# Moving the far-block decays of the chunk recurrence from GpSimd to the Vector engine, with the matching semaphore waits

A Trainium2 kernel in raw Bass, reviewed for correctness before it was run.

## The reference

~~~python
import numpy as np
import jax
import jax.numpy as jnp
def _softmax(x, axis=-1):
    return jax.nn.softmax(x, axis=axis)
def _gelu(x):
    return jax.nn.gelu(x, approximate=True)
def _silu(x):
    return jax.nn.silu(x)
def _sigmoid(x):
    return jax.nn.sigmoid(x)
def _layernorm(x, axis=-1, eps=1e-05):
    m = jnp.mean(x, axis=axis, keepdims=True)
    v = jnp.var(x, axis=axis, keepdims=True)
    return (x - m) / jnp.sqrt(v + eps)
def _scatter_add(tgt, idx, src, axis=0):
    return tgt.at[idx].add(src)
def _segment_sum(src, seg, n):
    return jax.ops.segment_sum(src, seg, n)
kernel_name = 'mk_prb_d1_jaxref_r8_e60e9e'
def setup_inputs(seed: int=0):
    np.random.seed(seed)
    _w = jnp.asarray
    def _L0_attn_setup():
        import jax, jax.numpy as jnp
        import numpy as np
        from jax import lax
        B, T, D = (2, 128, 256)
        H, DK, DV = (16, 128, 128)
        K_CONV = 4
        def _causal_dwconv(y, w, b):
            yc = y.transpose(0, 2, 1)
            out = lax.conv_general_dilated(yc, w, (1,), [(w.shape[-1] - 1, 0)], feature_group_count=yc.shape[1], dimension_numbers=('NCH', 'OIH', 'NCH'))
            return (out + b[None, :, None]).transpose(0, 2, 1)
        def _recurrence(q, k, v, a, beta):
            def step(S, xs):
                q_t, k_t, v_t, a_t, b_t = xs
                Sk = jnp.einsum('bhvk,bhk->bhv', S, k_t)
                S = a_t[..., None] * S - (b_t[..., None] * (Sk - v_t))[..., None] * k_t[:, :, None, :]
                o_t = jnp.einsum('bhvk,bhk->bhv', S, q_t)
                return (S, o_t)
            tfirst = lambda u: jnp.moveaxis(u, 1, 0)
            S0 = jnp.zeros((q.shape[0], q.shape[2], v.shape[3], q.shape[3]), q.dtype)
            _, o = lax.scan(step, S0, (tfirst(q), tfirst(k), tfirst(v), tfirst(a), tfirst(beta)))
            return jnp.moveaxis(o, 0, 1)
        def _forward(x, Wq, Wk, Wv, Wa, ba, Wb, bb, conv_q_w, conv_q_b, conv_k_w, conv_k_b, conv_v_w, conv_v_b, Wg, ln_g, ln_b, Wo):
            B_, T_, _ = x.shape
            q = jax.nn.silu(_causal_dwconv(x @ Wq.T, conv_q_w, conv_q_b))
            k = jax.nn.silu(_causal_dwconv(x @ Wk.T, conv_k_w, conv_k_b))
            v = jax.nn.silu(_causal_dwconv(x @ Wv.T, conv_v_w, conv_v_b))
            q = q.reshape(B_, T_, H, DK)
            k = k.reshape(B_, T_, H, DK) * DK ** (-0.5)
            v = v.reshape(B_, T_, H, DV)
            a = jax.nn.sigmoid(x @ Wa.T + ba).reshape(B_, T_, H, DV)
            beta = jax.nn.sigmoid(x @ Wb.T + bb)
            o = _recurrence(q, k, v, a, beta)
            mu = o.mean(-1, keepdims=True)
            var = ((o - mu) ** 2).mean(-1, keepdims=True)
            o = (o - mu) * lax.rsqrt(var + 1e-05) * ln_g + ln_b
            g = jax.nn.sigmoid(x @ Wg.T).reshape(B_, T_, H, DV)
            o = (o * g).reshape(B_, T_, H * DV)
            return o @ Wo.T
        key = jax.random.key(seed)
        ks = jax.random.split(key, 12)
        s = 0.02
        w = lambda k, shape: jax.random.normal(k, shape, jnp.float32) * s
        return {'x': jax.random.normal(ks[0], (B, T, D), jnp.float32), 'Wq': w(ks[1], (H * DK, D)), 'Wk': w(ks[2], (H * DK, D)), 'Wv': w(ks[3], (H * DV, D)), 'Wa': w(ks[4], (H * DV, D)), 'ba': jnp.zeros((H * DV,), jnp.float32), 'Wb': w(ks[5], (H, D)), 'bb': jnp.zeros((H,), jnp.float32), 'conv_q_w': w(ks[6], (H * DK, 1, K_CONV)), 'conv_q_b': jnp.zeros((H * DK,), jnp.float32), 'conv_k_w': w(ks[7], (H * DK, 1, K_CONV)), 'conv_k_b': jnp.zeros((H * DK,), jnp.float32), 'conv_v_w': w(ks[8], (H * DV, 1, K_CONV)), 'conv_v_b': jnp.zeros((H * DV,), jnp.float32), 'Wg': w(ks[9], (H * DV, D)), 'ln_g': jnp.ones((DV,), jnp.float32), 'ln_b': jnp.zeros((DV,), jnp.float32), 'Wo': w(ks[10], (D, H * DV))}
    _L0_attn_in = _L0_attn_setup()
    def _L0_ffn_setup():
        import jax, jax.numpy as jnp
        import numpy as np
        B, L, D = (2, 128, 256)
        E, TOP_K, RANK, DFF = (8, 2, 8, 688)
        def _lora(x, A, Bm, scale):
            return x @ A @ Bm * scale
        def _expert_lora(x, A, Bm, w, scale):
            xA = jnp.einsum('bld,edr->bler', x, A)
            xAB = jnp.einsum('bler,erd->bled', xA, Bm) * scale
            return (xAB * w).sum(axis=2)
        key = jax.random.key(seed)
        ks = jax.random.split(key, 18)
        r = lambda k, s, sc: jax.random.normal(k, s, dtype=jnp.float32) * sc
        inv_d = 1.0 / np.sqrt(D)
        inv_f = 1.0 / np.sqrt(DFF)
        return {'x': r(ks[0], (B, L, D), 1.0), 'W_router': r(ks[1], (D, E), inv_d), 'W_gate': r(ks[2], (D, DFF), inv_d), 'W_up': r(ks[3], (D, DFF), inv_d), 'W_down': r(ks[4], (DFF, D), inv_f), 'sA_gate': r(ks[5], (D, RANK), inv_d), 'sB_gate': r(ks[6], (RANK, DFF), 0.02), 'sA_up': r(ks[7], (D, RANK), inv_d), 'sB_up': r(ks[8], (RANK, DFF), 0.02), 'sA_down': r(ks[9], (DFF, RANK), inv_f), 'sB_down': r(ks[10], (RANK, D), 0.02), 'A_gate': r(ks[11], (E, D, RANK), inv_d), 'B_gate': r(ks[12], (E, RANK, DFF), 0.02), 'A_up': r(ks[13], (E, D, RANK), inv_d), 'B_up': r(ks[14], (E, RANK, DFF), 0.02), 'A_down': r(ks[15], (E, DFF, RANK), inv_f), 'B_down': r(ks[16], (E, RANK, D), 0.02), 'expert_bias': jnp.zeros((E,), dtype=jnp.float32)}
    _L0_ffn_in = _L0_ffn_setup()
    _d = {'L0_attn_x': _L0_attn_in['x'], 'L0_attn_Wq': _L0_attn_in['Wq'], 'L0_attn_Wk': _L0_attn_in['Wk'], 'L0_attn_Wv': _L0_attn_in['Wv'], 'L0_attn_Wa': _L0_attn_in['Wa'], 'L0_attn_ba': _L0_attn_in['ba'], 'L0_attn_Wb': _L0_attn_in['Wb'], 'L0_attn_bb': _L0_attn_in['bb'], 'L0_attn_conv_q_w': _L0_attn_in['conv_q_w'], 'L0_attn_conv_q_b': _L0_attn_in['conv_q_b'], 'L0_attn_conv_k_w': _L0_attn_in['conv_k_w'], 'L0_attn_conv_k_b': _L0_attn_in['conv_k_b'], 'L0_attn_conv_v_w': _L0_attn_in['conv_v_w'], 'L0_attn_conv_v_b': _L0_attn_in['conv_v_b'], 'L0_attn_Wg': _L0_attn_in['Wg'], 'L0_attn_ln_g': _L0_attn_in['ln_g'], 'L0_attn_ln_b': _L0_attn_in['ln_b'], 'L0_attn_Wo': _L0_attn_in['Wo'], 'L0_ffn_W_router': _L0_ffn_in['W_router'], 'L0_ffn_W_gate': _L0_ffn_in['W_gate'], 'L0_ffn_W_up': _L0_ffn_in['W_up'], 'L0_ffn_W_down': _L0_ffn_in['W_down'], 'L0_ffn_sA_gate': _L0_ffn_in['sA_gate'], 'L0_ffn_sB_gate': _L0_ffn_in['sB_gate'], 'L0_ffn_sA_up': _L0_ffn_in['sA_up'], 'L0_ffn_sB_up': _L0_ffn_in['sB_up'], 'L0_ffn_sA_down': _L0_ffn_in['sA_down'], 'L0_ffn_sB_down': _L0_ffn_in['sB_down'], 'L0_ffn_A_gate': _L0_ffn_in['A_gate'], 'L0_ffn_B_gate': _L0_ffn_in['B_gate'], 'L0_ffn_A_up': _L0_ffn_in['A_up'], 'L0_ffn_B_up': _L0_ffn_in['B_up'], 'L0_ffn_A_down': _L0_ffn_in['A_down'], 'L0_ffn_B_down': _L0_ffn_in['B_down'], 'L0_ffn_expert_bias': _L0_ffn_in['expert_bias']}
    _x0 = _d['L0_attn_x']
    _d['L0_attn_x'] = jax.random.normal(jax.random.fold_in(jax.random.key(seed), 1), (4, 512, 256), dtype=_x0.dtype)
    del _x0
    return _d
def reference(L0_attn_x, L0_attn_Wq, L0_attn_Wk, L0_attn_Wv, L0_attn_Wa, L0_attn_ba, L0_attn_Wb, L0_attn_bb, L0_attn_conv_q_w, L0_attn_conv_q_b, L0_attn_conv_k_w, L0_attn_conv_k_b, L0_attn_conv_v_w, L0_attn_conv_v_b, L0_attn_Wg, L0_attn_ln_g, L0_attn_ln_b, L0_attn_Wo, L0_ffn_W_router, L0_ffn_W_gate, L0_ffn_W_up, L0_ffn_W_down, L0_ffn_sA_gate, L0_ffn_sB_gate, L0_ffn_sA_up, L0_ffn_sB_up, L0_ffn_sA_down, L0_ffn_sB_down, L0_ffn_A_gate, L0_ffn_B_gate, L0_ffn_A_up, L0_ffn_B_up, L0_ffn_A_down, L0_ffn_B_down, L0_ffn_expert_bias):
    def _L0_attn_ref(x, Wq, Wk, Wv, Wa, ba, Wb, bb, conv_q_w, conv_q_b, conv_k_w, conv_k_b, conv_v_w, conv_v_b, Wg, ln_g, ln_b, Wo):
        import jax, jax.numpy as jnp
        import numpy as np
        from jax import lax
        B, T, D = (2, 128, 256)
        H, DK, DV = (16, 128, 128)
        K_CONV = 4
        def _causal_dwconv(y, w, b):
            yc = y.transpose(0, 2, 1)
            out = lax.conv_general_dilated(yc, w, (1,), [(w.shape[-1] - 1, 0)], feature_group_count=yc.shape[1], dimension_numbers=('NCH', 'OIH', 'NCH'))
            return (out + b[None, :, None]).transpose(0, 2, 1)
        def _recurrence(q, k, v, a, beta):
            def step(S, xs):
                q_t, k_t, v_t, a_t, b_t = xs
                Sk = jnp.einsum('bhvk,bhk->bhv', S, k_t)
                S = a_t[..., None] * S - (b_t[..., None] * (Sk - v_t))[..., None] * k_t[:, :, None, :]
                o_t = jnp.einsum('bhvk,bhk->bhv', S, q_t)
                return (S, o_t)
            tfirst = lambda u: jnp.moveaxis(u, 1, 0)
            S0 = jnp.zeros((q.shape[0], q.shape[2], v.shape[3], q.shape[3]), q.dtype)
            _, o = lax.scan(step, S0, (tfirst(q), tfirst(k), tfirst(v), tfirst(a), tfirst(beta)))
            return jnp.moveaxis(o, 0, 1)
        def _forward(x, Wq, Wk, Wv, Wa, ba, Wb, bb, conv_q_w, conv_q_b, conv_k_w, conv_k_b, conv_v_w, conv_v_b, Wg, ln_g, ln_b, Wo):
            B_, T_, _ = x.shape
            q = jax.nn.silu(_causal_dwconv(x @ Wq.T, conv_q_w, conv_q_b))
            k = jax.nn.silu(_causal_dwconv(x @ Wk.T, conv_k_w, conv_k_b))
            v = jax.nn.silu(_causal_dwconv(x @ Wv.T, conv_v_w, conv_v_b))
            q = q.reshape(B_, T_, H, DK)
            k = k.reshape(B_, T_, H, DK) * DK ** (-0.5)
            v = v.reshape(B_, T_, H, DV)
            a = jax.nn.sigmoid(x @ Wa.T + ba).reshape(B_, T_, H, DV)
            beta = jax.nn.sigmoid(x @ Wb.T + bb)
            o = _recurrence(q, k, v, a, beta)
            mu = o.mean(-1, keepdims=True)
            var = ((o - mu) ** 2).mean(-1, keepdims=True)
            o = (o - mu) * lax.rsqrt(var + 1e-05) * ln_g + ln_b
            g = jax.nn.sigmoid(x @ Wg.T).reshape(B_, T_, H, DV)
            o = (o * g).reshape(B_, T_, H * DV)
            return o @ Wo.T
        return _forward(x, Wq, Wk, Wv, Wa, ba, Wb, bb, conv_q_w, conv_q_b, conv_k_w, conv_k_b, conv_v_w, conv_v_b, Wg, ln_g, ln_b, Wo)
    def _L0_ffn_ref(x, W_router, W_gate, W_up, W_down, sA_gate, sB_gate, sA_up, sB_up, sA_down, sB_down, A_gate, B_gate, A_up, B_up, A_down, B_down, expert_bias):
        import jax, jax.numpy as jnp
        import numpy as np
        B, L, D = (2, 128, 256)
        E, TOP_K, RANK, DFF = (8, 2, 8, 688)
        def _lora(x, A, Bm, scale):
            return x @ A @ Bm * scale
        def _expert_lora(x, A, Bm, w, scale):
            xA = jnp.einsum('bld,edr->bler', x, A)
            xAB = jnp.einsum('bler,erd->bled', xA, Bm) * scale
            return (xAB * w).sum(axis=2)
        scale = 1.0 / RANK
        logits = x @ W_router
        scores = jax.nn.sigmoid(logits)
        biased = scores + expert_bias
        _, topk_idx = jax.lax.top_k(biased, TOP_K)
        topk_scores = jnp.take_along_axis(scores, topk_idx, axis=-1)
        topk_w = topk_scores / (topk_scores.sum(-1, keepdims=True) + 1e-08)
        one_hot = jax.nn.one_hot(topk_idx, E, dtype=x.dtype)
        expert_weights = (one_hot * topk_w[..., None]).sum(axis=2)
        w = expert_weights[..., None]
        gate = x @ W_gate + _lora(x, sA_gate, sB_gate, scale) + _expert_lora(x, A_gate, B_gate, w, scale)
        up = x @ W_up + _lora(x, sA_up, sB_up, scale) + _expert_lora(x, A_up, B_up, w, scale)
        hidden = jax.nn.silu(gate) * up
        out = hidden @ W_down + _lora(hidden, sA_down, sB_down, scale) + _expert_lora(hidden, A_down, B_down, w, scale)
        return out
    x = L0_attn_x
    xn = _layernorm(x, axis=-1)
    x = x + _L0_attn_ref(xn, L0_attn_Wq, L0_attn_Wk, L0_attn_Wv, L0_attn_Wa, L0_attn_ba, L0_attn_Wb, L0_attn_bb, L0_attn_conv_q_w, L0_attn_conv_q_b, L0_attn_conv_k_w, L0_attn_conv_k_b, L0_attn_conv_v_w, L0_attn_conv_v_b, L0_attn_Wg, L0_attn_ln_g, L0_attn_ln_b, L0_attn_Wo) + _L0_ffn_ref(xn, L0_ffn_W_router, L0_ffn_W_gate, L0_ffn_W_up, L0_ffn_W_down, L0_ffn_sA_gate, L0_ffn_sB_gate, L0_ffn_sA_up, L0_ffn_sB_up, L0_ffn_sA_down, L0_ffn_sB_down, L0_ffn_A_gate, L0_ffn_B_gate, L0_ffn_A_up, L0_ffn_B_up, L0_ffn_A_down, L0_ffn_B_down, L0_ffn_expert_bias)
    return x
_drawn_inputs = setup_inputs
def setup_inputs(seed=0):
    import zlib
    import numpy as np
    out = dict(_drawn_inputs(seed))
    spreads = {'L0_attn_ba': (0.0, 0.8),
     'L0_attn_bb': (0.0, 0.8),
     'L0_attn_conv_q_b': (0.0, 0.513),
     'L0_attn_conv_k_b': (0.0, 0.509),
     'L0_attn_conv_v_b': (0.0, 0.509),
     'L0_attn_ln_g': (1.0, 0.6),
     'L0_attn_ln_b': (0.0, 0.1),
     'L0_ffn_expert_bias': (0.0, 0.8)}
    factors = {'L0_attn_Wq': 8.0,
     'L0_attn_Wk': 8.0,
     'L0_attn_Wv': 8.0,
     'L0_attn_Wa': 8.0,
     'L0_attn_Wb': 8.0,
     'L0_attn_conv_q_w': 8.0,
     'L0_attn_conv_k_w': 8.0,
     'L0_attn_conv_v_w': 8.0,
     'L0_attn_Wg': 8.0,
     'L0_ffn_W_router': 8.0,
     'L0_ffn_sA_gate': 8.0,
     'L0_ffn_sB_gate': 8.0,
     'L0_ffn_sA_up': 8.0,
     'L0_ffn_sB_up': 8.0,
     'L0_ffn_sA_down': 8.0,
     'L0_ffn_sB_down': 8.0,
     'L0_ffn_A_gate': 8.0,
     'L0_ffn_B_gate': 8.0,
     'L0_ffn_A_up': 8.0,
     'L0_ffn_B_up': 8.0,
     'L0_ffn_A_down': 8.0,
     'L0_ffn_B_down': 8.0}
    for name, (base, spread) in spreads.items():
        noise = np.random.default_rng([zlib.crc32(name.encode()), seed]).standard_normal(out[name].shape)
        drawn = base * np.exp(spread * noise) if base else spread * noise
        out[name] = jnp.asarray(drawn.astype(out[name].dtype))
    for name, factor in factors.items():
        out[name] = (out[name] * factor).astype(out[name].dtype)
    return out
~~~

## The kernel before

This version passed the check below.

Parts that the change does not touch are left out, as marked.

~~~python
from contextlib import ExitStack
import concourse.bass as bass
from concourse import mybir
F32 = mybir.dt.float32
ALU = mybir.AluOpType
ACT = mybir.ActivationFunctionType
AX = mybir.AxisListType
B, T, D, H, DH = 4, 512, 256, 16, 128
NP = B * H
NT = B * T
KC = 4
HALO = KC - 1
E, R, DFF = 8, 8, 688
LR = E * R + R
NF = (DFF + 127) // 128
FW = (DFF + NF - 1) // NF
FT = [min(FW, DFF - FW * f) for f in range(NF)]
NX = NT // 128
CH = 512
NCH = NT // CH
C = 32
BL = 4
NB = C // BL
NS = T // C
BP = BL * NP
# ... lines 26 to 30 left out
EB0 = WB0 + 2 * H
WR0 = EB0 + E
NSMALL = WR0 + 2 * E
PT_ = 64
NPC = T // PT_
PC = B * PT_
PSC = PT_ // C
NQ = 3 * H // 4
JOBS = [("qkv"[x * 4 // H], 4 * (x % (H // 4)) + h, 1) for x in range(NQ) for h in range(4)] + [("a", 2 * i, 2) for i in range(H // 2)]
NJ = len(JOBS)
A_JOB = 4 * NQ
WSLOT = {"q": 0, "k": 1, "v": 2, "a": 3}
TAPS = KC - 1
LEVEL = [4, 8, 4, 16, 4, 8, 4, 32]
PT_AT = [0, 1, 2, 3, 5, 6, 7, 8]
N_PT = 12
SUB_AT = [16, 17, 19, 20, 24, 25, 27]
N_SUB = 28
NEST_BEFORE = [1, 2, 4, 4, 5, 6, 7]
EXT_BEFORE = [0, 1, 1, 3, 3, 4, 4, 7]
U_AT = [[], [0, 1], [2], [3, 4], [5], [6], [7], []]
ADD_AT = [[], [2, 3], [4, 5], [6, 7, 8, 9], [10, 11], [12, 13], [14, 15], []]
READ_AT = [[], [], [0, 1, 2], [3, 4, 5], [6, 7, 8], [9, 10], [11, 12, 13], [14, 15]]
PREP_AT = [[("g2", 0), ("g2", 1)], [("g0", 1), ("g4", 1)], [("sel", 2), ("sel", 3)], [("g0", 0), ("g4", 0)], [("sel", 0), ("sel", 1)],
           [("gl", 16), ("kt", 0)], [("gl", 8), ("kt", 1)], [("kt", 2), ("kt", 3)]]
KEYS_AT = [None, (4, 1), None, (4, 0), None, (16, 0), (8, 0), None]
IN_LAST = [("g0", 1), ("g4", 1), ("sel", 2), ("sel", 3)]
BY_ACT = ("g2", "sel", "kt")
A_ITEMS = [x for items in PREP_AT for x in items if x[0] in BY_ACT]
D_ITEMS = [x for items in PREP_AT for x in items if x[0] not in BY_ACT]
K_ITEMS = [x for x in KEYS_AT if x]
NA, ND, NK = len(A_ITEMS), len(D_ITEMS), len(K_ITEMS)
A_FIRST, D_FIRST, K_FIRST = 2, 4, 3
def slot_pairs(s):
    u, b = divmod(s, 2)
    return 2 * (u % 2) + b, 4 * (u // 2)
def build(nc, x_tm, wqT, wkT, wvT, waT, wgT, woT, small, w_gate, w_up, w_down, a_gate, b_gate,
          a_up, b_up, a_down, b_down, out):
    def dram(name, shape):
        return nc.dram_tensor(name, shape, F32, kind="Internal").ap()
# ... lines 71 to 79 left out
    with ExitStack() as ctx:
        def sb(name, shape):
            return ctx.enter_context(nc.sbuf_tensor(name, shape, F32))
        def sem(name):
            return ctx.enter_context(nc.semaphore(name))
        SM = sb("SM", [128, NSMALL])
# ... lines 86 to 89 left out
        NARENA = 52512
        arena = sb("arena", [128, NARENA])
        CW = SM[:, CW0:CW0 + 3 * KC * H].rearrange("p (x i h) -> p x i h", x=3, i=KC)
        CB = SM[:, CB0:CB0 + 3 * H].rearrange("p (x h) -> p x h", x=3)
        BA = SM[:, BA0:BA0 + H]
        BB = SM[0:H, BB0:BB0 + 1]
        LNG, LNB = SM[:, LN0:LN0 + 1], SM[:, LN0 + 1:LN0 + 2]
        WB = SM[:, WB0:WB0 + 2 * H].rearrange("p (c h) -> p c h", c=2)
        EB = SM[:, EB0:EB0 + E]
        WR = SM[:, WR0:WR0 + 2 * E].rearrange("p (c e) -> p c e", c=2)
        pos = [0]
        XNT_AT = NARENA - 2 * B * (HALO + T)
        def take(n):
            pos[0] += n
            assert pos[0] <= NARENA
            return arena[:, pos[0] - n:pos[0]]
        XNTf = arena[:, XNT_AT:NARENA]
        XNT = XNTf.rearrange("p (k b n) -> p k b n", k=2, b=B)
# ... lines 108 to 111 left out
        KQST = KQSTf.rearrange("k (l p e t) -> k p l e t", p=NP, e=2, t=BL)
        VST = VSTf.rearrange("v (l p t) -> v p l t", p=NP, t=BL)
        AST = ASTf.rearrange("v (l p t) -> v p l t", p=NP, t=BL)
        PRE = take(2 * 4 * B * (HALO + PT_)).rearrange("p (s h b n) -> p s h b n", s=2, h=4, b=B)
        ACC = take(3 * 4 * PC).rearrange("p (s h b n) -> p s h b n", s=3, h=4, b=B)
        assert pos[0] <= XNT_AT
        pos[0] = 0
        S = take(NP * DH).rearrange("v (p k) -> v p k", p=NP)
        Xf = [take(2 * C * NP)]
        PT32 = take(16 * DH).rearrange("r (g v) -> r g v", g=16)
        KBT = take(16 * DH).rearrange("r (g k) -> r g k", g=16)
        assert pos[0] <= after_w4
        KQ1 = take(2 * C * NP)
        KB = [take(C * NP).rearrange("k (p t) -> k p t", p=NP) for _ in range(2)]
        VAS = take(4 * 3 * BP).rearrange("v (s r p t) -> v s r p t", s=4, r=3, t=BL)
        EX = [take(7 * NP).rearrange("v (r p) -> v r p", r=7) for _ in range(2)]
        GB = take(4 * 16 * NP).rearrange("v (s p x) -> v s p x", s=4, x=16)
        Xf.append(take(2 * C * NP))
        P32, P16, P8, P4 = [take(n * NP).rearrange("v (p t) -> v p t", t=n) for n in (32, 16, 8, 4)]
        PTL = take(8 * DH)
        GL = {n: take(512) for n in (4, 8, 16)}
        G2 = take(16 * 2 * C)
        STR = take(2 * 4 * DH).rearrange("k (s g v) -> k s g v", s=2, g=4)
        TMP = take(6 * NP).rearrange("v (p x) -> v p x", x=6)
        GS = take(2 * 512).rearrange("r (w x) -> r w x", w=2)
        G0 = take(512)
        SEL = take(16 * 32).rearrange("r (s j m) -> r s j m", s=4, j=4)
        SELM = take(24)
        OT = take(BP).rearrange("v (p t) -> v p t", t=BL)
        assert pos[0] <= XNT_AT, (pos[0], XNT_AT)
        KQf = [XNTf[:, 0:2 * C * NP], KQ1]
        KQ = [x.rearrange("k (l p e t) -> k l p e t", p=NP, e=2, t=BL) for x in KQf]
        X = [x.rearrange("v (l p e t) -> v l p e t", p=NP, e=2, t=BL) for x in Xf]
        pos[0] = 0
        WO = take(H * D).rearrange("p (h d) -> p h d", h=H)
        OCf = take(CH * H)
        OC = OCf.rearrange("v (l h b t) -> v h b l t", h=H, b=B, t=BL)
        GATE = take(H * CH).rearrange("p (h n) -> p h n", h=H)
        BASEC = take(4 * D).rearrange("p (q d) -> p q d", q=4)
        SQO = take(2 * CH).rearrange("p (s n) -> p s n", s=2)
        RSTD = take(2 * CH).rearrange("p (s n) -> p s n", s=2)
        NRM = take(2 * CH).rearrange("p (s n) -> p s n", s=2)
        AFF = take(2 * CH).rearrange("p (s n) -> p s n", s=2)
        Z = take(2 * CH).rearrange("p (s n) -> p s n", s=2)
        YT = take(2 * CH).rearrange("p (c n) -> p c n", c=2)
        centre = take(128)
        WGT = take(2 * H * DH).rearrange("p (c n) -> p c n", c=2)
        assert pos[0] <= XNT_AT
        pos[0] = after_w4
        XIN = take(NX * D).rearrange("p (n d) -> p n d", n=NX)
        XNf = take(NX * D)
        XN = XNf.rearrange("p (n d) -> p n d", n=NX)
        GT = XNf[:, 0:NX * 64].rearrange("p (n a b) -> p n a b", n=NX, a=E)
        EQ = XNf[:, 1024:1024 + NX * 64].rearrange("p (n a b) -> p n a b", n=NX, a=E)
        WEXP = XNf[:, 2048:2048 + NX * LR].rearrange("p (n l) -> p n l", n=NX)
        HID = XNf[:, 0:NF * CH].rearrange("p (f t) -> p f t", f=NF)
        WG = take(2 * DFF).rearrange("p (c f) -> p c f", c=2)
        WU = take(2 * DFF).rearrange("p (c f) -> p c f", c=2)
        WD = take(NF * D).rearrange("p (f d) -> p f d", f=NF)
        BG = take(DFF)
        BU = take(DFF)
        AD = take(NF * LR).rearrange("p (f l) -> p f l", f=NF)
        AG = take(2 * LR).rearrange("p (c l) -> p c l", c=2)
        AU = take(2 * LR).rearrange("p (c l) -> p c l", c=2)
        BD = take(D)
        WT = take(NT)
        XAG = take(CH)
        XAU = take(CH)
        SG = take(2 * CH).rearrange("p (s t) -> p s t", s=2)
        SQ = SG.rearrange("p s t -> p (s t)")
        HAD = take(CH)
        BASE = take(2 * D).rearrange("p (s d) -> p s d", s=2)
        ST8 = take(8 * NX).rearrange("p (k n) -> p k n", k=8)
        SC = take(NX * E).rearrange("p (n e) -> p n e", n=NX)
        BI = take(NX * E).rearrange("p (n e) -> p n e", n=NX)
        RK = take(NX * E).rearrange("p (n e) -> p n e", n=NX)
        tri = take(E * E).rearrange("p (e f) -> p e f", e=E)
        BT = take(NT)[0:H, :]
        assert pos[0] <= XNT_AT
        PS = ctx.enter_context(nc.psum_tensor("PS", [128, 8 * 512], F32))
        def bank(i, n=512, k=1):
            return PS[:, 512 * i:512 * i + n * k]
        ld_x = [sem(f"ld_x{c}") for c in range(4)]
        ld_small, ld_ffn, ld_attn = sem("ld_small"), sem("ld_ffn"), sem("ld_attn")
# ... lines 196 to 249 left out
        def _(sp):
# ... lines 251 to 282 left out
            with sp.Fori(0, NPC) as c:
                two = bass.ds(c * PSC, PSC)
                blocks = bass.ds(c * (PSC * NB), PSC * NB)
                sp.wait_ge(kb_stored, c * 16 + 16)
                sp.dma_start(KBST, beta_d[bass.ds(c, 1), :].to_broadcast([128, PSC * NP * C])).then_inc(beta_in, 16)
                sp.wait_ge(silu_done, c * NQ + 3 + 2 * NQ // 3)
                sp.dma_start(kq_d[two].rearrange("s k x -> k s x"), KQSTf.rearrange("k (s x) -> k s x", s=PSC)).then_inc(kq_stored, 16)
# ... lines 290 to 299 left out
            def at(n):
                return slice(n, n + 1) if isinstance(n, int) else bass.ds(n, 1)
            def load_kq(n, c):
                sp.dma_start(KQf[c], kq_d[at(n)].rearrange("s k x -> k (s x)")).then_inc(kq_in[c], 16)
            def load_kb(n, c):
                sp.dma_start(KB[c].rearrange("k p t -> k (p t)"), kb_d[at(n)].rearrange("s k x -> k (s x)")).then_inc(kb_in[c], 16)
                sp.dma_start(EX[c].rearrange("v r p -> v (r p)"), e_d[at(n)].rearrange("s v x -> v (s x)")).then_inc(e_in[c], 16)
            def load_vas(n, m):
                sp.dma_start(VAS[:, m % 4].rearrange("v r p t -> v (r p t)"), vas_d[:, at(n * NB + m)].rearrange("v l r x -> v (l r x)")).then_inc(vas_in[m % 4], 16)
            def load_gb(n, m):
                sp.wait_ge(g_stored[m // 2 % 2], n * 32 + (16 * (m // 4) + 16))
                sp.dma_start(GB[:, m % 4].rearrange("v p x -> v (p x)"), g_d[at(n), 16 * NP * m:16 * NP * (m + 1)].to_broadcast([128, 16 * NP])).then_inc(gb_in[m % 4], 16)
            def store_gs(n, w, item):
                sp.wait_ge(pa_done, item)
# ... lines 314 to 329 left out
            def chunk(n, i, c, nxt, nxt2):
                for m in range(NB):
# ... lines 332 to 334 left out
                    if m < NB - 2:
                        load_gb(n, m + 2)
                    elif nxt:
                        load_gb(n + 1, m + 2 - NB)
                    if m == 4 and nxt:
# ... lines 340 to 345 left out
                    sp.wait_ge(o_ready, n * NB + m + 1)
                    sp.dma_start(o_d[at(n)][:, :, m].rearrange("s v x -> v (s x)"), VAS[:, m % 4, 0].rearrange("v p t -> v (p t)")).then_inc(o_stored[m % 4], 16)
                    if m < 4 or nxt:
                        sp.wait_ge(o_stored[m % 4], n * 32 + (16 * (m // 4) + 16))
                        load_vas(n if m < 4 else n + 1, (m + 4) % NB)
                if nxt2:
                    sp.wait_ge(pa_full, n * NA + A_FIRST + NA)
                    sp.wait_ge(s_scaled, n * 16 + 16)
                    sp.wait_ge(p_ext, n * 7 + 7)
                    sp.wait_ge(nested, n * 7 + 7)
                    load_kb(n + 2, c)
            chunks(sp, chunk)
# ... lines 358 to 378 left out
        def _(pool):
# ... lines 380 to 392 left out
            KBS = KBST.rearrange("k (s p l t) -> k s p l t", s=PSC, p=NP, t=BL)
            A4 = ASTf.rearrange("v (n t) -> v n t", t=BL)
            S4 = SFSTf.rearrange("v (n t) -> v n t", t=BL)
            blk = SFSTf.rearrange("v (s l o p t) -> v s l o p t", s=PSC, o=2, p=NP, t=BL)[:, :, :, :, :, 3]
            ES = EST.rearrange("v (s r p) -> v s r p", s=PSC, r=7)
            with pool.Fori(0, NPC) as c:
# ... lines 399 to 416 left out
                    tt(ES[:, s, 0:4], blk[:, s, :, 0], blk[:, s, :, 1], ALU.mult).then_inc(sf_step, 1)
                pool.wait_ge(sf_step, c * 10 + 6)
                for s in range(PSC):
                    e8 = ES[:, s, 0:4].rearrange("v (i o) p -> v i o p", o=2)
                    tt(ES[:, s, 4:6], e8[:, :, 0], e8[:, :, 1], ALU.mult).then_inc(sf_step, 1)
                pool.wait_ge(sf_step, c * 10 + 8)
                for s in range(PSC):
                    tt(ES[:, s, 6], ES[:, s, 4], ES[:, s, 5], ALU.mult).then_inc(sf_step, 1)
            pool.wait_ge(job_full, NPC * NJ)
            for stored in (kq_stored, kb_stored, v_stored, a_stored, sf_stored, e_stored):
                pool.wait_ge(stored, 16 * NPC + 16)
            for tile in (S, PT32, KBT):
                nc.gpsimd.memset(tile, 0.0).then_inc(zeros, 1)
            for tile in (Xf[0], G2):
                nc.gpsimd.memset(tile, 0.0).then_inc(zeros, 1)
            def chunk(n, i, c, nxt, nxt2):
                d = 1 - c
                Xc = X[c]
                def decay(lo, hi, factor):
                    xs = Xc[:, lo:hi].rearrange("v l p e t -> v l p (e t)")
                    tt(xs, xs, factor.unsqueeze(1).unsqueeze(3).to_broadcast([128, hi - lo, NP, 2 * BL]), ALU.mult).then_inc(nested, 1)
                def block_decay(m):
                    return VAS[:, m % 4, 2, :, 3]
                def outputs(m):
                    k = n * 24 + 3 * m
                    pool.wait_ge(x_sub, n * NB * 3 + (3 * m + 3))
                    tt(OT, Xc[:, m, :, 0, :], GB[:, m % 4, :, 12:16], ALU.mult).then_inc(o_step, 1)
                    ov = VAS[:, m % 4, 0]
                    tt(ov, VAS[:, m % 4, 1], Xc[:, m, :, 1, :], ALU.mult).then_inc(o_step, 1)
                    pool.wait_ge(o_step, k + 2)
                    tt(ov, OT, ov, ALU.subtract).then_inc(o_step, 1)
                    pool.wait_ge(o_step, k + 3)
                    nc.gpsimd.nop().then_inc(o_ready, 1)
                for m in range(NB):
                    if m == 0:
                        pool.wait_ge(e_in[c], i * 16 + 16)
                        pool.wait_ge(vas_in[0], n * 32 + 16)
                        pool.wait_ge(corr_sub, n * N_SUB + 4)
                        decay(1, 2, block_decay(0))
                        pool.wait_ge(corr_sub, n * N_SUB + 12)
                        decay(2, 4, EX[c][:, 0])
                    elif m == 1:
                        pool.wait_ge(corr_sub, n * N_SUB + 16)
                        decay(4, 8, EX[c][:, 4])
                    elif m == 2:
                        pool.wait_ge(vas_in[2], n * 32 + 16)
                        pool.wait_ge(corr_sub, n * N_SUB + SUB_AT[1] + 2)
                        pool.wait_ge(nested, n * 7 + 2)
                        decay(3, 4, block_decay(2))
                    elif m == 4:
                        pool.wait_ge(vas_in[0], n * 32 + 32)
                        pool.wait_ge(corr_sub, n * N_SUB + SUB_AT[3] + 2)
                        pool.wait_ge(nested, n * 7 + 3)
                        decay(5, 6, block_decay(4))
                    elif m == 6:
                        pool.wait_ge(vas_in[2], n * 32 + 32)
                        pool.wait_ge(corr_sub, n * N_SUB + SUB_AT[5] + 2)
                        pool.wait_ge(nested, n * 7 + 6)
                        decay(7, 8, block_decay(6))
                    if m > 0:
                        outputs(m - 1)
                        if m == 4:
                            pool.wait_ge(corr_sub, n * N_SUB + SUB_AT[3] + 4)
                            decay(6, 8, EX[c][:, 2])
                outputs(NB - 1)
            chunks(pool, chunk)
        @block.scalar
        def _(act):
            act.wait_ge(consts, 6)
            for c in range(4):
                act.wait_ge(ln_var, c + 1)
                nc.scalar.activation(ST8[:, 2, 4 * c:4 * c + 4], ST8[:, 1, 4 * c:4 * c + 4], ACT.Sqrt,
                                     bias=eps[:, 0:1], scale=1.0 / D).then_inc(ln_std, 1)
                if c > 0:
                    for k in range(2):
                        act.wait_ge(xnT_psum, 2 * (c - 1) + k + 1)
                        nc.scalar.copy(XNT[:, k, c - 1, HALO:HALO + T], bank(2 * (c - 1) + k)).then_inc(xnT_ready, 1)
            for k in range(2):
                act.wait_ge(xnT_psum, 6 + k + 1)
                nc.scalar.copy(XNT[:, k, 3, HALO:HALO + T], bank(6 + k)).then_inc(xnT_ready, 1)
            act.wait_ge(logits, 1)
            nc.scalar.activation(SC[:, :, :], bank(0, 128).rearrange("p (n e) -> p n e", n=NX), ACT.Sigmoid).then_inc(scores, 1)
            for b in range(B):
# ... lines 500 to 520 left out
            with act.Fori(0, NPC) as c:
                def job(g):
# ... lines 523 to 525 left out
                    if kind == "a":
                        for k in range(nh):
                            h = h0 + k
                            ins = nc.scalar.activation(AST[:, 4 * h:4 * h + 4], bk[:, PC * k:PC * (k + 1)].rearrange("v (b l t) -> v b l t", b=B, t=BL),
                                                       ACT.Sigmoid, bias=BA[:, h:h + 1])
                        ins.then_inc(job_free, 1)
# ... lines 532 to 538 left out
                def silu(x):
# ... lines 540 to 547 left out
                    dst = VST[:, pp] if x >= 2 * NQ // 3 else KQST[:, pp, :, 1 - x // 4, :]
                    nc.scalar.activation(dst, ACC[:, x % 3].rearrange("p h b (l t) -> p (h b) l t", t=BL), ACT.Silu).then_inc(silu_done, 1)
                for x in range(NQ):
                    act.wait_ge(silu_done, c * NQ + x + 1)
# ... lines 552 to 563 left out
            def key_copy(c, L, half):
                kb = KB[c]
                if L == 4:
                    src, dst = kb.rearrange("k p (i o t) -> k i o p t", i=2, t=4)[:, half], PTL.rearrange("k (o p t) -> k o p t", p=NP, t=4)
                elif L == 8:
                    src, dst = kb.rearrange("k p (i o t) -> k i o p t", o=2, t=8)[:, :, 0], PTL.rearrange("k (i p t) -> k i p t", p=NP, t=8)
                else:
                    src, dst = kb[:, :, 0:16], PTL.rearrange("k (p t) -> k p t", t=16)
                nc.scalar.copy(dst, src).then_inc(kc_ready, 1)
            def evac(what, which, bk, count):
                act.wait_ge(pa_full, count)
                src = bank(bk)
                if what == "sel":
                    dst = GS[:, which % 2]
                elif what == "kt":
                    dst = KBT[:, 4 * which:4 * which + 4].rearrange("r g k -> r (g k)")
                else:
# ... lines 581 to 590 left out
            def chunk(n, i, c, nxt, nxt2):
                d = 1 - c
                def decay(s):
                    j, g0 = slot_pairs(s)
                    act.wait_ge(s_updated, n * 16 + s + 1)
                    for gi in range(4):
                        p = 4 * (g0 + gi) + j
                        ins = nc.scalar.mul(S[:, p, :], S[:, p, :], EX[c][:, 6, p:p + 1])
                    ins.then_inc(s_scaled, 1)
                def state_copy(s):
# ... lines 601 to 609 left out
                def corr_copy(m):
                    L = LEVEL[m]
# ... lines 612 to 619 left out
                for m in range(NB):
# ... lines 621 to 623 left out
                    def next_evac():
                        if evacs:
                            x, b = evacs.pop(0)
                            what, w = x
                            if what == "sel" and w >= 2:
                                act.wait_ge(g_stored[w % 2], n * 32 + 16)
                            elif what == "sel":
                                act.wait_ge(g_stored[w % 2], n * 32 + 32)
                            evac(what, w, b, a_item(n, x, nxt))
                    if m == 2:
                        act.wait_ge(e_in[c], i * 16 + 16)
                    if reads:
                        decay(reads[0])
# ... lines 637 to 695 left out
        def _(dve):
            tt = nc.vector.tensor_tensor
            for c in range(4):
# ... lines 699 to 703 left out
                dve.wait_ge(ln_step, 5 * c + 2)
                tt(XN[:, cs, :], XIN[:, cs, :], ST8[:, 3, cs].unsqueeze(2).to_broadcast([128, 4, D]), ALU.add).then_inc(ln_step, 1)
                dve.wait_ge(ln_step, 5 * c + 3)
                tt(SQ.rearrange("p (n d) -> p n d", n=4), XN[:, cs, :], XN[:, cs, :], ALU.mult).then_inc(ln_step, 1)
# ... lines 708 to 711 left out
                dve.wait_ge(ln_step, 5 * c + 5)
                tt(XN[:, cs, :], XN[:, cs, :], ST8[:, 4, cs].unsqueeze(2).to_broadcast([128, 4, D]), ALU.mult).then_inc(xn_ready, 1)
            dve.wait_ge(consts, 8)
            for L in (4, 8, 16):
# ... lines 716 to 719 left out
            def link(ins):
                ins.then_inc(rt_step, 1)
                steps[0] += 1
                dve.wait_ge(rt_step, steps[0])
            link(tt(BI[:, :, :], SC[:, :, :], EB.unsqueeze(1).to_broadcast([128, NX, E]), ALU.add))
            other = BI.unsqueeze(2).to_broadcast([128, NX, E, E])
            own = BI.unsqueeze(3).to_broadcast([128, NX, E, E])
            dve.wait_ge(xnT_ready, 8)
            link(tt(GT, other, own, ALU.is_gt))
            link(tt(EQ, other, own, ALU.is_equal))
            link(tt(EQ, EQ, tri[:, :, :].unsqueeze(1).to_broadcast([128, NX, E, E]), ALU.mult))
            link(tt(GT, GT, EQ, ALU.add))
            link(nc.vector.tensor_reduce(RK[:, :, :], GT, AX.X, ALU.add))
# ... lines 733 to 737 left out
            link(nc.vector.tensor_scalar(ST8[:, 6, :], ST8[:, 6, :], 1.0 / R, None, ALU.mult))
            link(tt(RK[:, :, :], RK[:, :, :], ST8[:, 6, :].unsqueeze(2).to_broadcast([128, NX, E]), ALU.mult))
            link(nc.vector.memset(WEXP[:, :, E * R:LR], 1.0 / R))
            link(nc.vector.tensor_copy(WEXP[:, :, 0:E * R].rearrange("p n (e r) -> p n e r", e=E),
                                       RK.unsqueeze(3).to_broadcast([128, NX, E, R])))
            assert steps[0] == 15
            dve.wait_ge(wT_ready, 4)
# ... lines 745 to 773 left out
            def key_mask(dst, bk, L, count):
# ... lines 775 to 777 left out
                tt(dst.rearrange("r (a p x) -> r a p x", p=w, x=8), bank(bk, size).rearrange("r (a p x) -> r a p x", p=w, x=8),
                   mask[L][:, :].unsqueeze(1).unsqueeze(3).to_broadcast([128, rows, w, 8]), ALU.mult).then_inc(pd_done, 1)
            dve.wait_ge(zeros, 5)
            dve.wait_ge(masks, 3)
# ... lines 782 to 785 left out
            dve.wait_ge(sel_step, 2)
            tt(both, own.unsqueeze(2).to_broadcast([128, 4, 4]), quad.unsqueeze(1).to_broadcast([128, 4, 4]), ALU.mult).then_inc(sel_step, 1)
            dve.wait_ge(sel_step, 3)
            nc.vector.tensor_copy(SEL.rearrange("r s j m -> r (s j) m"), SELM[:, 8:24].unsqueeze(2).to_broadcast([128, 16, 32])).then_inc(sel_step, 1)
            key_mask(G0, 0, 4, 1)
            key_mask(GL[4][:, 0:256], 1, 4, 2)
            key_mask(GL[16], 0, 16, 3)
            key_mask(GL[8], 1, 8, 4)
            def chunk(n, i, c, nxt, nxt2):
                Xc = X[c]
                def head_sub(b, hf):
                    dst = Xc[:, b, 32 * hf:32 * hf + 32].rearrange("v (g j) e t -> v g j (e t)", j=4)
                    src = PS[:, 2048 * (1 - hf):2048 * (2 - hf)].rearrange("v (j g l x) -> v l g j x", j=4, g=8, l=NB)[:, b]
                    dve.wait_ge(corr_full, n * 9 + 1 + hf)
                    tt(dst, dst, src, ALU.subtract).then_inc(corr_sub, 1)
                def level_sub(m, k):
                    L = LEVEL[m]
                    dst = Xc[:, m + 1 + k].rearrange("v (g j p) e t -> v g j (p e t)", j=4, p=32 // L)
                    src = PS[:, 0:2048].rearrange("v (j x) -> v j x", j=4)[:, :, 0:32 * L].rearrange("v j (g l x) -> v l g j x", g=L // 2, l=L // 4)[:, k]
                    dve.wait_ge(corr_full, n * 9 + 2 + m + 1)
                    dve.wait_ge(nested, n * 7 + NEST_BEFORE[m])
                    tt(dst, dst, src, ALU.subtract).then_inc(corr_sub, 1)
                def state_add(s):
                    j, g0 = slot_pairs(s)
                    dst = S.rearrange("v (g j) k -> v j g k", j=4)[:, j, g0:g0 + 4]
                    dve.wait_ge(up_psum, n * 8 + s // 2 + 1)
                    tt(dst, dst, bank(4 + s % 2).rearrange("v (g k) -> v g k", g=4), ALU.subtract).then_inc(s_updated, 1)
                def extend(dst, src, factor, L, count):
                    if count:
                        dve.wait_ge(p_ext, n * 7 + count)
                    tt(dst, src, factor.unsqueeze(2).to_broadcast([128, NP, L]), ALU.mult).then_inc(p_ext, 1)
                for m in range(NB):
                    sl = m % 4
                    V, A, SF = [VAS[:, sl, r] for r in range(3)]
                    Xb = Xc[:, m]
                    k4 = n * NB * BL + BL * m
                    k3 = n * NB * 3 + 3 * m
                    W = Xb[:, :, 0, :]
                    def add(t):
                        if t == 0:
                            dve.wait_ge(vas_in[sl], n * 32 + (16 * (m // 4) + 16))
                            dve.wait_ge(corr_sub, n * N_SUB + (2 if m == 0 else SUB_AT[m - 1] + 1))
                        else:
                            dve.wait_ge(x_dec, k3 + t)
                        tt(W[:, :, t], V[:, :, t], W[:, :, t], ALU.add).then_inc(v_add, 1)
                    def dec(t):
                        if t > 0:
                            dve.wait_ge(x_sub, k3 + t)
                        xs = Xb[:, :, :, t + 1:4]
                        tt(xs, xs, A[:, :, t].unsqueeze(2).unsqueeze(3).to_broadcast([128, NP, 2, 3 - t]), ALU.mult).then_inc(x_dec, 1)
                    def weigh(t):
                        if t == 0:
                            dve.wait_ge(gb_in[sl], n * 32 + (16 * (m // 4) + 16))
                            dve.wait_ge(v_add, k4 + 1)
                        else:
                            dve.wait_ge(x_sub, k3 + t)
                        a, w = (0, 6, 10)[t], 6 - 2 * t
                        tt(TMP[:, :, 0:w], GB[:, sl, :, a:a + w], W[:, :, t].unsqueeze(2).to_broadcast([128, NP, w]), ALU.mult).then_inc(wg_mul, 1)
                    def sub(t):
                        dve.wait_ge(wg_mul, k3 + t + 1)
                        dve.wait_ge(v_add, k4 + t + 2)
                        xs = Xb[:, :, :, t + 1:4]
                        tt(xs, xs, TMP[:, :, 0:6 - 2 * t].rearrange("v p (e t) -> v p e t", e=2), ALU.subtract).then_inc(x_sub, 1)
                    Pt, at = {4: (P4, 0), 8: (P8, 4), 16: (P16, 12), 32: (P32, 28)}[LEVEL[m]]
                    if m == 0:
# ... lines 851 to 861 left out
                    if m == 0:
                        for b in range(2, 5):
                            head_sub(b, 1)
                    elif LEVEL[m - 1] == 16:
                        level_sub(m - 1, 2)
                    weigh(1)
# ... lines 868 to 870 left out
                    if m == 0:
                        for b in range(5, NB):
                            head_sub(b, 1)
                    elif LEVEL[m - 1] == 16:
                        level_sub(m - 1, 3)
                    elif m == 1 and nxt:
                        state_add(0)
                        state_add(1)
# ... lines 879 to 883 left out
                    if m == 7 and nxt:
                        dve.wait_ge(p_ext, n * 7 + 7)
                    tt(Pt[:, :, at:at + 3], W[:, :, 0:3], SF[:, :, 0:3], ALU.mult).then_inc(p_head, 1)
                    sub(2)
                    dve.wait_ge(x_sub, k3 + 3)
                    nc.vector.tensor_copy(Pt[:, :, at + 3], W[:, :, 3]).then_inc(p_ready, 1)
                    if m == 3 and nxt:
                        state_add(6)
                        state_add(7)
                    for bk, (what, w) in enumerate(items_of(m, nxt)):
                        if what == "g0":
                            dve.wait_ge(pa_full, a_item(n, ("sel", 3), nxt) if w == 0 else n * NA + A_FIRST)
                            key_mask(G0, bk, 4, d_item(n, (what, w)))
                        elif what == "g4":
                            key_mask(GL[4][:, 256 * w:256 * (w + 1)], bk, 4, d_item(n, (what, w)))
                        elif what == "gl":
                            key_mask(GL[w], bk, w, d_item(n, (what, w)))
                    if m == 0:
                        for b in range(2, NB):
                            head_sub(b, 0)
                        dve.wait_ge(p_head, n * NB + 1)
                        dve.wait_ge(p_ready, n * NB + 1)
                        dve.wait_ge(vas_in[1], n * 32 + 16)
                        extend(P8[:, :, 0:4], P4, VAS[:, 1, 2, :, 3], 4, 0)
                    if nxt:
                        for s in ADD_AT[m]:
                            if m != 3 or s >= 8:
                                state_add(s)
                    if m == 2:
                        dve.wait_ge(p_head, n * NB + 3)
                        dve.wait_ge(p_ready, n * NB + 3)
                        dve.wait_ge(vas_in[3], n * 32 + 16)
                        dve.wait_ge(e_in[c], i * 16 + 16)
                        extend(P16[:, :, 8:12], P4, VAS[:, 3, 2, :, 3], 4, 1)
                        extend(P16[:, :, 0:8], P8, EX[c][:, 1], 8, 1)
                    elif m == 4:
                        dve.wait_ge(p_head, n * NB + 5)
                        dve.wait_ge(p_ready, n * NB + 5)
                        dve.wait_ge(vas_in[1], n * 32 + 32)
                        extend(P8[:, :, 0:4], P4, VAS[:, 1, 2, :, 3], 4, 3)
                        if nxt:
                            extend(P32[:, :, 0:16], P16, EX[c][:, 5], 16, 3)
                    elif m == 5 and nxt:
                        dve.wait_ge(p_head, n * NB + 6)
                        dve.wait_ge(p_ready, n * NB + 6)
                        extend(P32[:, :, 16:24], P8, EX[c][:, 3], 8, 4)
                    elif m == 6 and nxt:
                        dve.wait_ge(p_head, n * NB + 7)
                        dve.wait_ge(p_ready, n * NB + 7)
                        dve.wait_ge(vas_in[3], n * 32 + 32)
                        extend(P32[:, :, 24:28], P4, VAS[:, 3, 2, :, 3], 4, 4)
            chunks(dve, chunk)
            nc.vector.nop().then_inc(fin, 1)
# ... lines 937 to 964 left out
        def _(pe):
# ... lines 966 to 994 left out
            with pe.Fori(0, NCH) as c:
                xs = [XNT[:, k, bass.ds(c, 1), HALO:HALO + T].rearrange("p a n -> p (a n)") for k in range(2)]
                for j, a in enumerate((AG, AU)):
                    pe.wait_ge(had_ready, c + 1)
                    for k in range(2):
                        ins = mm(bank(4 + j)[0:LR, :], a[:, k, :], xs[k], start=(k == 0), stop=(k == 1))
                    ins.then_inc(xa_psum, 1)
                for f in range(NF):
# ... lines 1003 to 1005 left out
                    for j, (w, b, xa) in enumerate(((WG, BG, XAG), (WU, BU, XAU))):
                        o = bank(2 * (f % 2) + j)[0:FT[f], :]
                        for k in range(2):
                            mm(o, w[:, k, fs], xs[k], start=(k == 0), stop=False)
                        if f == 0:
                            pe.wait_ge(xa_ready, c * 2 + j + 1)
# ... lines 1012 to 1061 left out
            def level_products(what, w, c, bk, kc_count):
                pe.wait_ge(kc_ready, kc_count)
                if what == "gl":
                    L = w
                    G = L // 2
# ... lines 1067 to 1103 left out
            def chunk(n, i, c, nxt, nxt2):
# ... lines 1105 to 1125 left out
                def update(u):
                    if u == 0:
                        pe.wait_ge(corr_sub, n * N_SUB + 16)
                    else:
                        pe.wait_ge(s_updated, n * 16 + 2 * u)
# ... lines 1131 to 1136 left out
                def corr_transposes(m):
                    L = LEVEL[m]
                    P = {4: P4, 8: P8, 16: P16, 32: P32}[L].rearrange("v p t -> v (p t)")
                    pe.wait_ge(p_head, n * NB + m + 1)
                    pe.wait_ge(p_ready, n * NB + m + 1)
                    pe.wait_ge(corr_sub, n * N_SUB + (10 if m == 0 else N_SUB if m == NB - 1 else SUB_AT[m]))
                    if m % 2 == 1:
                        pe.wait_ge(p_ext, n * 7 + EXT_BEFORE[m])
# ... lines 1145 to 1149 left out
                def corrections(m):
                    L = LEVEL[m]
                    G = L // 2
# ... lines 1153 to 1159 left out
                def prep(m, bk, x):
                    what, w = x
                    if bk == 0:
                        pe.wait_ge(corr_sub, n * N_SUB + (10 if m == 0 else N_SUB if m == NB - 1 else SUB_AT[m]))
                    if what == "sel":
                        block_products(w, bk, d_item(n, ("g0", w // 2)))
# ... lines 1166 to 1211 left out
            pe.wait_ge(xnT_in, 16)
            pe.wait_ge(corr_sub, N_SUB * NS)
            pe.wait_ge(pt_ready, N_PT * NS - 4)
            def gate(h, c, b):
# ... lines 1216 to 1219 left out
            def project_out(c, more):
                for h in range(H + 4):
                    if h < H:
# ... lines 1223 to 1225 left out
                        if h >= 3:
                            pe.wait_ge(normed, c * H + h - 2)
                        mm(bank(h % 3).rearrange("v (b l t) -> v b l t", b=B, t=BL), centre, OC[:, h], start=True, stop=True).then_inc(cen_psum, 1)
                    j = h - 1
                    if 0 <= j < H:
# ... lines 1231 to 1259 left out
def kernel(**inputs):
# ... lines 1261 to 1294 left out
    args = [nc.dram_tensor(k, v.shape, mybir.dt.from_np(v.dtype), kind="ExternalInput").ap() for k, v in arrays.items()]
    args.append(nc.dram_tensor("out", (NT, D), F32, kind="ExternalOutput").ap())
# ... lines 1297 to 1301 left out
~~~

## The change

The multiplications that carry a block's decay into the later blocks of `X` move from the Pool queue to the Vector queue. There the new `far_decay` runs once at the end of each block `m < NB - 1`, just before the level corrections that need it. Pool keeps only `outputs(m)`, which it now issues in the same iteration as block `m`. `NEST_BEFORE` becomes 1 to 7, because the decays now complete strictly in block order.

~~~diff
--- before.py
+++ after.py
@@ -45,9 +45,9 @@
 PT_AT = [0, 1, 2, 3, 5, 6, 7, 8]
 N_PT = 12
 SUB_AT = [16, 17, 19, 20, 24, 25, 27]
 N_SUB = 28
-NEST_BEFORE = [1, 2, 4, 4, 5, 6, 7]
+NEST_BEFORE = [1, 2, 3, 4, 5, 6, 7]
 EXT_BEFORE = [0, 1, 1, 3, 3, 4, 4, 7]
 U_AT = [[], [0, 1], [2], [3, 4], [5], [6], [7], []]
 ADD_AT = [[], [2, 3], [4, 5], [6, 7, 8, 9], [10, 11], [12, 13], [14, 15], []]
 READ_AT = [[], [], [0, 1, 2], [3, 4, 5], [6, 7, 8], [9, 10], [11, 12, 13], [14, 15]]
@@ -431,13 +431,8 @@
                 nc.gpsimd.memset(tile, 0.0).then_inc(zeros, 1)
             def chunk(n, i, c, nxt, nxt2):
                 d = 1 - c
                 Xc = X[c]
-                def decay(lo, hi, factor):
-                    xs = Xc[:, lo:hi].rearrange("v l p e t -> v l p (e t)")
-                    tt(xs, xs, factor.unsqueeze(1).unsqueeze(3).to_broadcast([128, hi - lo, NP, 2 * BL]), ALU.mult).then_inc(nested, 1)
-                def block_decay(m):
-                    return VAS[:, m % 4, 2, :, 3]
                 def outputs(m):
                     k = n * 24 + 3 * m
                     pool.wait_ge(x_sub, n * NB * 3 + (3 * m + 3))
                     tt(OT, Xc[:, m, :, 0, :], GB[:, m % 4, :, 12:16], ALU.mult).then_inc(o_step, 1)
@@ -448,38 +443,11 @@
                     pool.wait_ge(o_step, k + 3)
                     nc.gpsimd.nop().then_inc(o_ready, 1)
                 for m in range(NB):
                     if m == 0:
-                        pool.wait_ge(e_in[c], i * 16 + 16)
                         pool.wait_ge(vas_in[0], n * 32 + 16)
-                        pool.wait_ge(corr_sub, n * N_SUB + 4)
-                        decay(1, 2, block_decay(0))
-                        pool.wait_ge(corr_sub, n * N_SUB + 12)
-                        decay(2, 4, EX[c][:, 0])
-                    elif m == 1:
-                        pool.wait_ge(corr_sub, n * N_SUB + 16)
-                        decay(4, 8, EX[c][:, 4])
-                    elif m == 2:
-                        pool.wait_ge(vas_in[2], n * 32 + 16)
-                        pool.wait_ge(corr_sub, n * N_SUB + SUB_AT[1] + 2)
-                        pool.wait_ge(nested, n * 7 + 2)
-                        decay(3, 4, block_decay(2))
-                    elif m == 4:
-                        pool.wait_ge(vas_in[0], n * 32 + 32)
-                        pool.wait_ge(corr_sub, n * N_SUB + SUB_AT[3] + 2)
-                        pool.wait_ge(nested, n * 7 + 3)
-                        decay(5, 6, block_decay(4))
-                    elif m == 6:
-                        pool.wait_ge(vas_in[2], n * 32 + 32)
-                        pool.wait_ge(corr_sub, n * N_SUB + SUB_AT[5] + 2)
-                        pool.wait_ge(nested, n * 7 + 6)
-                        decay(7, 8, block_decay(6))
-                    if m > 0:
-                        outputs(m - 1)
-                        if m == 4:
-                            pool.wait_ge(corr_sub, n * N_SUB + SUB_AT[3] + 4)
-                            decay(6, 8, EX[c][:, 2])
-                outputs(NB - 1)
+                        pool.wait_ge(gb_in[0], n * 32 + 16)
+                    outputs(m)
             chunks(pool, chunk)
         @block.scalar
         def _(act):
             act.wait_ge(consts, 6)
@@ -813,8 +781,11 @@
                 def extend(dst, src, factor, L, count):
                     if count:
                         dve.wait_ge(p_ext, n * 7 + count)
                     tt(dst, src, factor.unsqueeze(2).to_broadcast([128, NP, L]), ALU.mult).then_inc(p_ext, 1)
+                def far_decay(lo, hi, factor):
+                    xs = Xc[:, lo:hi].rearrange("v l p e t -> v l p (e t)")
+                    tt(xs, xs, factor.unsqueeze(1).unsqueeze(3).to_broadcast([128, hi - lo, NP, 2 * BL]), ALU.mult).then_inc(nested, 1)
                 for m in range(NB):
                     sl = m % 4
                     V, A, SF = [VAS[:, sl, r] for r in range(3)]
                     Xb = Xc[:, m]
@@ -904,8 +875,20 @@
                         dve.wait_ge(p_head, n * NB + 1)
                         dve.wait_ge(p_ready, n * NB + 1)
                         dve.wait_ge(vas_in[1], n * 32 + 16)
                         extend(P8[:, :, 0:4], P4, VAS[:, 1, 2, :, 3], 4, 0)
+                    if m < NB - 1:
+                        dve.wait_ge(corr_sub, n * N_SUB + (16, 17, 19, 20, 24, 25, 27)[m])
+                        if m > 0:
+                            dve.wait_ge(nested, n * 7 + m)
+                        else:
+                            dve.wait_ge(e_in[c], i * 16 + 16)
+                        if m % 2 == 0:
+                            far_decay(m + 1, m + 2, SF[:, :, 3])
+                        elif m == 3:
+                            far_decay(4, 8, EX[c][:, 4])
+                        else:
+                            far_decay(m + 1, m + 3, EX[c][:, m // 2])
                     if nxt:
                         for s in ADD_AT[m]:
                             if m != 3 or s >= 8:
                                 state_add(s)
~~~

## The check

The check is the build for the chip, then a run in the instruction-level simulator with its race detector on. The run must end, and the outputs must be finite and agree with the reference within bounds. The ways it can end:

A. it passes
B. a data race: two accesses to the same memory (SBUF, PSUM or DRAM) that nothing orders, a PSUM bank conflict among them
C. a semaphore race: a wait that different increments can meet, or an increment or clear that is not ordered with a wait and can change what the wait sees
D. deadlock or hang: instructions wait on each other for ever, whether the build finds the cycle, the simulator stops, or the run times out
E. NaN or inf turns up in an output or on the way
F. wrong values: finite, but they differ from the reference by more than the check allows
G. a read of memory that was never written or still holds another tile's data, or an access out of bounds
H. the build refuses the kernel: no space, an operand or instruction that the hardware rules do not allow, or a check of the builder such as low-precision accumulation
I. the chip stops the program with an error

## The review, before the run

**Arithmetic and order of the decays.** The old set was X[1] by block 0, X[2:4] by `EX[0]`, X[4:8] by `EX[4]`, X[3] by block 2, X[5] by block 4, X[6:8] by `EX[2]` and X[7] by block 6. The new branches give the same seven. Even m uses `SF[:, :, 3]`, which is `VAS[:, m % 4, 2, :, 3]`. m=3 uses `EX[c][:, 4]`, and m=1 and m=5 use `EX[c][:, m // 2]`, that is 0 and 2. Each decay falls before `level_sub(m, k)`, which is issued in iteration m+1. Values are safe.

**`corr_sub`.** By the end of m=0 all 16 head subtractions are issued. The level subtractions then bring the count to 17, 19, 20, 24, 25 and 27 by the ends of m=1 to 6. The literal tuple matches, and each wait is met by earlier Vector instructions. Safe.

**`nested`.** There are seven increments per chunk, in the last chunk too. For m > 0 `far_decay` at m waits for `n * 7 + m`, and `level_sub(m)` waits for m+1. SP's `sp.wait_ge(nested, n * 7 + 7)` still guards the reload of `EX[c]`. No cycle and no count drift.

**`EX`.** `e_in[c]` is waited for at m=0 on the Vector engine, before any use. Safe.

**`X`.** Pool's `outputs(m)` reads X[m] after `x_sub` reaches 3m+3. `far_decay` writes only from X[m+1] on. Disjoint.

**Pool waits removed.** Pool now waits on `vas_in` and `gb_in` only for slot 0. For the other slots the order is indirect: the Vector engine waits for `vas_in[sl]` and `gb_in[sl]` before the `x_sub` that Pool waits for. The old code relied on this for slots 1 and 3. Safe.

**Operands.** The access patterns are those Pool used, all on 128 partitions from partition 0. No PSUM is involved. Safe.

**`VAS` slot reuse, the least trusted place.** SP reloads a whole slot, all three rows r, once the output is stored:
`sp.wait_ge(o_ready, n * NB + m + 1)`, the store, `sp.wait_ge(o_stored[m % 4], ...)`, then `load_vas(n if m < 4 else n + 1, (m + 4) % NB)`.
So every reader of `VAS[:, m % 4]` must come before `o_ready` number m+1.

- Before the change this held. Pool's `decay(1, 2, block_decay(0))` preceded `outputs(0)` in Pool's own queue, and likewise for blocks 2, 4 and 6.
- The visible Vector reads of that slot (`add`, `dec`, the `Pt` head with `SF[:, :, 0:3]`, and the `extend` calls, which read blocks 1, 3, 5 and 7 ahead of time) all precede `sub(2)`. `sub(2)` supplies the `x_sub` count that Pool waits for.
- The new `far_decay(m + 1, m + 2, SF[:, :, 3])` comes after `sub(2)`, the tensor copy, the key masks and, at m=0, six more head subtractions.

Take n=0, m=0. `sub(2)` brings `x_sub` to 3. Pool runs `outputs(0)` and raises `o_ready` to 1. SP stores, waits for `o_stored[0]` and issues `load_vas(0, 4)` into slot 0, r=2 included. Meanwhile the Vector engine may still be waiting for `corr_full` in `head_sub`, with the read of `VAS[:, 0, 2, :, 3]` ahead of it. `nested` would show that the read is finished, but SP waits for it only at the end of the chunk, and only when `nxt2`.

The other visible SP wait in iteration 0 is `g_stored` for block 2, from work prepared earlier. The left-out SP lines appear to hold the `store_gs` calls and the m=4 prefetch. The old code needed no Vector wait there. Slot 2 at m=2, slot 0 at m=4 and slot 2 at m=6 show the same pattern whenever a reload follows.

The store's DMA latency probably lets the read win in time. The Trainium skill's DMA page puts the fixed cost of a DMA at about 2 µs. That is luck rather than order, and a detector that follows semaphores should report the DMA write against the Vector read. If the write did win, X[1] would be scaled by block 4's decay.

Chances: A 0.10, B 0.82, C 0.02, D 0.02, E 0.01, F 0.02, G 0.00, H 0.01, I 0.00.

Forecast: B

## The result

The version failed with a data race.

~~~text
RaceCondition: Single-core race (core 0)
WRITE(arena) without proper synchronization with prior op READ(arena) which is DVE instruction #1315, but this WRITE is only synchronized with DVE instructions through #1306. The current op is SDMA packets on HWDGE queue of SP (qSPDynamicHW) engines 0,1,2,3,4,5,6,7,8,9,10,11,12,13,14,15 (#112 on engine 0).
Prior Instruction I-3955 : DVE TensorTensor wait:S[e_in0]>=R[DVE_tmp_3952] out=[dt.float32@arena_set+8704:[[52512, 128], [1, 512]]] in=[dt.float32@arena_set+8704:[[52512, 128], [1, 512]], dt.float32@arena_set+25091:[[52512, 128], [4, 64], [0, 8]]] op=AluOpType.mult  update:S[nested]++1
Current Instruction I-278 :  SP DMACopy out=[dt.float32@arena_set+24576:[[52512, 128], [1, 768]], R64[SP_bcreg0_lo:SP_bcreg0_hi]] in=[dt.float32@vas_d_set:R[SP_tmp_276][[98304, 128], [1, 768]], R64[SP_bcreg0_lo:SP_bcreg0_hi]] queue=qSPDynamicHW mode=Copy oob_is_err=True cce_op=AluOpType.bypass single_packet=False ant_dge_precooked=True  update:S[vas_in0]+=16
~~~

## The repair

A later version passed the same check. Against the failing version:

~~~diff
--- before.py
+++ after.py
@@ -341,18 +341,20 @@
                         sp.wait_ge(corr_full, n * 9 + 2)
                         if nxt2:
                             load_kq(n + 2, c)
                         else:
                             sp.dma_start(XNTf, xnT_d).then_inc(xnT_in, 16)
                     sp.wait_ge(o_ready, n * NB + m + 1)
                     sp.dma_start(o_d[at(n)][:, :, m].rearrange("s v x -> v (s x)"), VAS[:, m % 4, 0].rearrange("v p t -> v (p t)")).then_inc(o_stored[m % 4], 16)
                     if m < 4 or nxt:
                         sp.wait_ge(o_stored[m % 4], n * 32 + (16 * (m // 4) + 16))
+                        if m % 2 == 0:
+                            sp.wait_ge(nested, n * 7 + (m + 1))
                         load_vas(n if m < 4 else n + 1, (m + 4) % NB)
                 if nxt2:
                     sp.wait_ge(pa_full, n * NA + A_FIRST + NA)
                     sp.wait_ge(s_scaled, n * 16 + 16)
                     sp.wait_ge(p_ext, n * 7 + 7)
                     sp.wait_ge(nested, n * 7 + 7)
                     load_kb(n + 2, c)
             chunks(sp, chunk)
             for s in range(4):
~~~

## Why

**The fault.** The change puts a late Vector read of a `VAS` slot behind the signal that the SP queue takes to mean the slot is free. The read is `far_decay(m + 1, m + 2, SF[:, :, 3])`, where `SF` is `VAS[:, m % 4, 2]`. The overwrite is `load_vas(n if m < 4 else n + 1, (m + 4) % NB)`, which refills all three rows of the slot.

**What SP waits for.** Before the refill it waits for `o_ready` at `n * NB + m + 1`, stores the block, and waits for `o_stored[m % 4]`. Pool raises `o_ready` at the end of `outputs(m)`, and `outputs(m)` starts from `x_sub` at 3m+3, which `sub(2)` supplies. The chain therefore orders the refill after `sub(2)` and after nothing later on the Vector queue. In the old code the even-block decays sat on Pool ahead of `outputs(m)`, so `o_ready` covered them too.

**Matching the message.** The arena offsets identify both accesses.

- `S` takes 8192 elements, so `Xf[0]` starts at 8192 and X[1] at 8704, with 512 elements. This is the output of the prior instruction.
- `S`, `Xf[0]`, `PT32`, `KBT`, `KQ1` and the two `KB` tiles add up to 24576, where `VAS` slot 0 begins. The DMA writes 768 elements there, which is 3 × `BP`.
- The Vector read starts at 25091 = 24576 + 512 + 3, which is row 2, t = 3, with step 4 over 64 pairs.

With the fused wait on `e_in0`, this is `far_decay(1, 2, SF[:, :, 3])` at m=0 of a chunk with c=0. The DMA is the refill of slot 0 with block 4.

The message says the write is ordered only through Vector instruction 1306, while the read is 1315. After `sub(2)` at m=0 the code issues one tensor copy, six `head_sub(b, 0)`, one `extend` and then `far_decay`, so the decay is ninth. That fits 1306 + 9, provided that `items_of(0, nxt)` yields no Vector item and that separate waits are not numbered. Both points rest on left-out lines or on the tool's numbering.

**The repair.** For even m, SP now runs `sp.wait_ge(nested, n * 7 + (m + 1))` before `load_vas`. The decay at block m raises `nested` to n·7 + m + 1 on completion. The decays run in order, because for m > 0 each first waits for `n * 7 + m`. The wait therefore cannot be met before the reading decay is finished, and the refill is truly ordered after it. This is a cure.

Odd blocks need no wait. Their decays read `EX`, which SP reloads only after `nested` reaches `n * 7 + 7`. The `extend` calls read blocks 1, 3, 5 and 7 one block ahead, before `sub(2)` of the block that owns the slot.

In the lines shown, the added wait closes no cycle: the Vector work before each decay uses `VAS` and `GB` loads that SP issued earlier. The pass of the later version agrees. Every line of the repair belongs to the fix. The new `NEST_BEFORE` values and Pool's shortened waits were left alone and played no part in this fault.

**Not settled.** The tool names only the pair at m=0. The same exposure at m=2, and at m=4 and m=6 when another chunk follows, is read from the printed code; no tool message shows it. The message does not name the chunk index n.

## On a chip

Yes, it could do harm. If the refill landed first, X[1] would be scaled by block 4's decay, and nothing in the kernel would report it. The Trainium skill's big-picture page calls unsynced concurrent access to the same memory a real hazard, but whether the store's latency and Pool's work would always let the read win was not run.

## The review in hindsight

The review named both the cause and the letter. The deciding step was to write down what a slot reload rests on, "every reader of `VAS[:, m % 4]` must come before `o_ready` number m+1", and then to place each Vector read before or after `sub(2)`. Of the printed Vector reads of block m's slot, only the new decay at even m fell after it.

One detail is wrong. The review says the Vector engine "may still be waiting for `corr_full` in `head_sub`". At that point only `head_sub(b, 0)` calls are left, and they wait for `n * 9 + 1`. Earlier in the same iteration `head_sub(b, 1)` had already waited for `n * 9 + 2`, so that wait is already met. What can delay the decay is the instructions queued between `sub(2)` and it, with their other waits such as `vas_in[1]` and `e_in[c]`, not a stall on `corr_full`. The verdict does not depend on this.

"The store's DMA latency probably lets the read win in time" is also a guess that no run supports. It did not mislead, since the review rightly refused to count timing as order.

## What to carry to other kernels

When work moves from one engine's queue to another, list every buffer it reads or writes and find which semaphore permits that buffer's reuse. If that semaphore covered the read only through the old queue's program order, the move removes that protection. Check whether the moved read comes before or after the instruction that feeds the release. If it comes after, make the refill wait on the moved instruction's own completion, as the repair does with `nested`, and check that the new wait closes no cycle.
